# A change to a kernel

A Trainium2 kernel in raw Bass. Each change is traced through the code before it is run; then its result is given, and at the end why.

## The inputs

The reference program's inputs, by name, type and shape:

~~~text
x: float32 [1, 4096, 512]
ctx_1024: float32 [1, 3202, 512]
itok_BxS2_4_31999: int32 [1, 3202]
ctxb_2048x64: float32 [1, 3202, 64]
L0_xattn_A: float32 [64, 64]
L0_xattn_Bmat: float32 [512, 64]
L0_xattn_Cmat: float32 [64, 512]
L0_xattn_W_in: float32 [512, 512]
L0_xattn_b_in: float32 [512]
L0_xattn_W_qkv: float32 [1536, 512]
L0_xattn_b_qkv: float32 [1536]
L0_xattn_W_o: float32 [512, 512]
L0_xattn_b_o: float32 [512]
L0_xattn_W_prog: float32 [512, 64]
L0_xattn_b_prog: float32 [512]
L0_xattn_g1: float32 [512]
L0_xattn_beta1: float32 [512]
L0_xattn_g2: float32 [512]
L0_xattn_beta2: float32 [512]
~~~

## The kernel

This version passes the check below. Parts that the changes do not touch are left out, as marked.

~~~python
from contextlib import ExitStack
import concourse.bass as bass
from concourse import mybir
F32 = mybir.dt.float32
F32R = mybir.dt.float32r
I32 = mybir.dt.int32
ALU = mybir.AluOpType
ACT = mybir.ActivationFunctionType
AX_X = mybir.AxisListType.X
P = 128
T = 4096
KEYS = 3202
NT = -(-KEYS // P)
KPAD = NT * P
H = 512
FC = H // P
NH = 8
HD = H // NH
SD = 64
EPS = 1e-5
SCALE = HD ** -0.5
GT = 2
GW = GT * P
X_G = T // GW
C_G = KPAD // GW
NG = X_G + C_G
X_SLOTS = 8
QB = 512
QT = QB // P
PAIRS = NH // 2
BLOCKS = T // QB
UNITS = BLOCKS * PAIRS
NJ = NT // 2
PAD_SCORE = -2.0 ** 100
TAIL = 6 * QB
TAIL_N = KEYS - TAIL
NM = 6 * QT + 2
M_BEFORE = [[2 * j] for j in range(NJ - 1)] + [[25]]
M_MID = [[24] if j == 9 else [] for j in range(NJ)]
M_AFTER = [[2 * j + 1] for j in range(NJ - 1)] + [[]]
M_ORDER = [m for j in range(NJ) for m in M_BEFORE[j] + M_MID[j] + M_AFTER[j]]
D_TILES = [4, 8, 11, 14, 17, 20, 23]
P_TILES = [t for t in range(NT) if t not in D_TILES]
PT_SLOTS = 4
LCH = 16
NCH = T // LCH
TOL2 = 2.0 ** -38
MOD_LO = 96
def wait(eng, sem, value):
    if value > 0:
        eng.wait_ge(sem, value)
def projected(n):
    return 4 * (n + 1) if n < X_G else 4 * X_G + 6 * (n + 1 - X_G)
def x_slot(n):
    return n % X_SLOTS if n < NG - 1 else (NG - 1 - 4) % X_SLOTS
def x_before(n):
    return n - X_SLOTS if n < NG - 1 else n - 4
def x_turn(n):
    return sum(x_slot(m) == x_slot(n) for m in range(n + 1))
def added_by(n):
    u, t = divmod(n, NT)
    if t in D_TILES:
        return True, 16 * (len(D_TILES) * u + D_TILES.index(t) + 1)
    return False, len(P_TILES) * u + P_TILES.index(t) + 1
def build(nc, x, ctx, ctxb, w_qkv_t, w_o_t, w_in, bmat, w_prog_t, a_t, cmat, cols, bo_rows, b_prog, out):
    es = ExitStack()
    with es:
        base = -(-nc.sbuf_base // 32) * 32
        es.enter_context(nc.sbuf_tensor("arena", [P, 53200], F32))
        def at(name, shape, offset, dt=F32):
            return nc.alloc_sbuf_tensor_at(name, shape, dt, offset=base + 4 * offset)
        def sem(name):
            return es.enter_context(nc.semaphore(name))
        q_scratch = nc.dram_tensor("q_scratch", [BLOCKS, 2, PAIRS, P, QB], F32).ap()
        o_scratch = nc.dram_tensor("o_scratch", [BLOCKS, 2, PAIRS, P, QB], F32).ap()
        VV = PAIRS * 2 * KPAD
        RR = VV + NT * H
        kk = at("kk", [P, PAIRS, 2, KPAD], 0, F32R)
# ... lines 79 to 88 left out
        def xs(n):
            return x_slots[x_slot(n)]
        def wq(lo):
            return kk[:, 0, lo, 0:FC * H].rearrange("p (c n) -> p c n", c=FC)
        def q_stage(slot, lo):
            return kk[:, 1 + slot, lo, 0:FC * GW].rearrange("p (c k) -> p c k", c=FC)
        def n_part(slot, lo):
            return kk[:, :, lo, TAIL:KPAD] if slot else n0[:, lo]
        qh = [at("qh0", [P, QB], RR + 11264, F32R)] + [at(f"qh{i}", [P, QB], RR + QB * (i - 1), F32R) for i in (1, 2)]
        ql = [at(f"ql{i}", [P, QB], RR + 1024 + QB * i, F32R) for i in (0, 1)]
        sh = [at(f"sh{i}", [P, QB], RR + 2048 + QB * i, F32R) for i in (0, 1)]
        sums = at("sums", [P, PT_SLOTS + 3, 2 * QB], RR + 3072)
        acc0, pt, acc1, accp = sums[:, 0], sums[:, 1:1 + PT_SLOTS], sums[:, PT_SLOTS + 1], sums[:, PT_SLOTS + 2]
        ost = at("ost", [P, 2, QB], RR + 10240, F32R)
        mxp = at("mxp", [P, QT, HD + 1], RR + 11776)
        mx_part = at("mx_part", [P, QT, 2, 7], RR + 12040)
# ... lines 105 to 115 left out
        ones = at("ones", [P, HD], RR + 12864)
# ... lines 117 to 126 left out
        cu = small[0:SD, 30:31]
        pad = small[:, 31:32]
        bqkv = small[:, 32:44].rearrange("p (w c) -> p w c", w=3)
        wo_raw = at("wo_raw", [P, FC, H], 0)
        wo_hl = at("wo_hl", [P, 2, FC, H], 2048, F32R)
        og = at("og", [P, 2, 2, FC, GW], 6144, F32R)
        xb = at("xb", [P, 2, GT, H], 10240)
        bo = at("bo", [P, H], 12288)
        bvb = at("bvb", [P, FC, P], 12800)
        x1 = at("x1", [P, T // P, H], 13312)
        su = at("su", [P, T + LCH], 29696)
        nt = at("nt", [P, 2, FC, GW], 33816)
        xn = at("xn", [P, GT, H], 35864)
        work = at("work", [P, 1024], 36888)
        s_all = at("s_all", [P, T], 0)
        u_high = at("u_high", [P, T], RR + 8192)
        c1 = at("c1", [P, H], RR, F32R)
        c2 = at("c2", [P, H], RR + 512, F32R)
# ... lines 145 to 166 left out
        ps = es.enter_context(nc.psum_tensor("ps", [P, 8, 512], F32))
# ... lines 168 to 174 left out
        ln_step = sem("ln_step"); ln_ready = sem("ln_ready"); normed = sem("normed"); turned = sem("turned")
        n_hi = sem("n_hi"); n_ready = sem("n_ready"); proj_done = sem("proj_done")
        q_hi = sem("q_hi"); q_ready = sem("q_ready"); q_stored = [sem("q_stored_0"), sem("q_stored_1")]
        v_ready = sem("v_ready"); k_hi = sem("k_hi"); k_ready = sem("k_ready")
        qh_loaded = [sem(f"qh_loaded_{i}") for i in range(3)]; ql_loaded = [sem(f"ql_loaded_{i}") for i in range(2)]
        max_done = sem("max_done"); max_taken = sem("max_taken"); max_ready = sem("max_ready")
        max_turned = sem("max_turned"); shift_ready = sem("shift_ready")
        scored = sem("scored"); exped = sem("exped"); pv_done = sem("pv_done")
        added_d = sem("added_d"); added_p = sem("added_p"); summed = sem("summed"); sum_spread = sem("sum_spread")
        rden_ready = sem("rden_ready"); o_taken = sem("o_taken"); o_scaled = sem("o_scaled")
        o_hi = sem("o_hi"); o_lo = sem("o_lo"); o_stored = sem("o_stored")
        wo_loaded = sem("wo_loaded"); bo_loaded = sem("bo_loaded"); wo_hi = sem("wo_hi"); wo_lo = sem("wo_lo")
# ... lines 187 to 189 left out
        ln2_ready = sem("ln2_ready"); normed2 = sem("normed2"); n2_turned = sem("n2_turned"); n2t_ready = sem("n2t_ready")
# ... lines 191 to 199 left out
        def halves(ap):
            return ap.rearrange("p (c k) -> p c k", c=2)
        def scan_halves():
            return ((h, slice(h * NCH // 2, (h + 1) * NCH // 2)) for h in (0, 1))
        @block.sync
        def _(sp):
            def load_xs(n):
                wait(sp, turned, 2 * (x_before(n) + 1))
                src = x.rearrange("(g t p) f -> g p t f", p=P, t=GT)[n] if n < X_G \
                    else ctx.rearrange("(g t p) f -> g p t f", p=P, t=GT)[n - X_G]
                sp.dma_start(xs(n)[:, :, :], src).then_inc(xs_loaded[x_slot(n)], 16)
            def store_q(n):
                sp.wait_ge(q_ready, FC * (n + 1))
                b, half = n // 2, n % 2
                for lo in (0, 1):
                    sp.dma_start(q_scratch[b, lo].rearrange("c p k -> p c k")[:, :, half * GW:(half + 1) * GW],
                                 q_stage(n % 2, lo).bitcast(F32)).then_inc(q_stored[n % 2], 16)
            def load_qh(w):
                b, p = divmod(w, PAIRS)
                sp.dma_start(qh[w % 3][:, :].bitcast(F32), q_scratch[b, 0, p]).then_inc(qh_loaded[w % 3], 16)
            def load_ql(w):
                b, p = divmod(w, PAIRS)
                sp.dma_start(ql[w % 2][:, :].bitcast(F32), q_scratch[b, 1, p]).then_inc(ql_loaded[w % 2], 16)
            sp.dma_start(col[:, :, :], cols).then_inc(cols_loaded, 16)
            load_xs(0)
            sp.dma_start(w3[:, 0], w_qkv_t[:, 0]).then_inc(w_loaded[0], 16)
            for n in (1, 2, 3):
# ... lines 227 to 235 left out
            for n in range(X_SLOTS, NG):
# ... lines 237 to 239 left out
                if n == X_SLOTS + X_G + 1:
                    for half in (0, 1):
                        sp.wait_ge(q_stored[half], 32 * (X_G // 2))
                    load_qh(0)
            sp.wait_ge(proj_done, projected(NG - 1))
            load_ql(0)
            for w in (1, 2):
                load_qh(w)
            def store_o(u):
                b, p = divmod(u, PAIRS)
                sp.wait_ge(o_lo, u + 1)
                sp.dma_start(o_scratch[b].rearrange("l c p k -> c p l k")[p], ost[:, :, :].bitcast(F32)).then_inc(o_stored, 16)
            def load_og(d):
                for lo in (0, 1):
                    src = o_scratch[d // 2, lo].rearrange("c p k -> p c k")[:, :, (d % 2) * GW:(d % 2 + 1) * GW]
                    sp.dma_start(og[:, d % 2, lo].bitcast(F32), src).then_inc(og_loaded[d % 2], 16)
            def load_x2(d):
                sp.dma_start(xb[:, d % 2], x.rearrange("(g t p) f -> g p t f", p=P, t=GT)[d])\
                    .then_inc(x2_loaded[d % 2], 16)
            for u in range(UNITS):
                wait(sp, scored, NT * u)
                if u + 1 < UNITS:
                    load_ql(u + 1)
                if 0 < u < UNITS - 2:
                    load_qh(u + 2)
                if 0 < u < UNITS - 1:
                    store_o(u - 1)
                if u == UNITS - 1:
                    sp.dma_start(wo_raw[:, :, :], w_o_t).then_inc(wo_loaded, 16)
                    sp.dma_start(bo[:, :], bo_rows).then_inc(bo_loaded, 16)
                    for d in (0, 1):
                        load_x2(d)
                    store_o(u - 1)
                    sp.wait_ge(o_stored, 16 * (UNITS - 1))
                    for d in (0, 1):
                        load_og(d)
            sp.wait_ge(summed, 2 * UNITS)
            sp.wait_ge(pv_done, NT * UNITS)
            sp.dma_start(cb_sb[:, :, :], ctxb).then_inc(mod_loaded, 16)
            sp.dma_start(wp_sb[:, :], w_prog_t).then_inc(mod_loaded, 16)
# ... lines 280 to 290 left out
            for d in range(X_G):
                sp.wait_ge(f_added, GT * (d + 1))
                sp.dma_start(out.rearrange("(g t p) f -> g p t f", p=P, t=GT)[d],
                             x1[:, GT * d:GT * (d + 1), :]).then_inc(stored, 16)
            sp.wait_ge(stored, 16 * X_G)
        @block.gpsimd
        def _(pool):
            nc.gpsimd.memset(ident[:, :], 0.0).then_inc(consts, 1)
            pool.wait_ge(consts, 1)
            nc.gpsimd.affine_select(out=ident[:, :], in_=ident[:, :], compare_op=ALU.not_equal, fill=1.0,
                                    base=0, pattern=[[-1, P]], channel_multiplier=1).then_inc(consts, 1)
# ... lines 302 to 310 left out
            for w in (1, 2):
# ... lines 312 to 315 left out
                for c in range(FC):
                    pool.wait_ge(wkv_hi, FC * (w - 1) + (c + 1))
                    nc.gpsimd.tensor_tensor(wkv[:, w - 1, 1, c], w3[:, w, c], wkv[:, w - 1, 0, c].bitcast(F32),
                                            ALU.subtract).then_inc(wkv_lo, 1)
            pool.wait_ge(proj_done, projected(NG - 1))
            for slot in (0, 1):
                ins = nc.gpsimd.memset(sh[slot][:, :].bitcast(F32), 0.0)
            ins.then_inc(ones_set, 1)
            def add_tile(u, t):
                n = NT * u + t
                pool.wait_ge(exped, n + 1)
                if t == 0:
                    wait(pool, summed, 2 * u)
                    nc.gpsimd.tensor_copy(accp[:, :], pt[:, n % PT_SLOTS]).then_inc(added_p, 1)
                else:
                    pool.wait_ge(added_p, added_by(n)[1] - 1)
                    nc.gpsimd.tensor_tensor(accp[:, :], accp[:, :], pt[:, n % PT_SLOTS], ALU.add).then_inc(added_p, 1)
            def send_tile(u, t):
                n = NT * u + t
                pool.wait_ge(exped, n + 1)
                if t == D_TILES[0]:
                    wait(pool, summed, 2 * u)
                    nc.gpsimd.dma_start(acc1[:, :], pt[:, n % PT_SLOTS]).then_inc(added_d, 16)
                else:
                    pool.wait_ge(added_d, added_by(n)[1] - 16)
                    nc.gpsimd.dma_start(acc1[:, :], pt[:, n % PT_SLOTS], accum_op=ALU.add).then_inc(added_d, 16)
            def low_o(u):
                pool.wait_ge(o_hi, u + 1)
                nc.gpsimd.tensor_tensor(ost[:, 1], oraw[:, :], ost[:, 0].bitcast(F32), ALU.subtract).then_inc(o_lo, 1)
            for u in range(UNITS):
                for t in range(NT):
# ... lines 347 to 349 left out
                        add_tile(u, t)
                    if t == 22 and u > 0:
                        low_o(u - 1)
            low_o(UNITS - 1)
            pool.wait_ge(bo_ready, 1)
            for d in range(X_G):
                pool.wait_ge(x2_loaded[d % 2], 16 * (d // 2 + 1))
                for t in range(GT):
                    ins = nc.gpsimd.tensor_tensor(xb[:, d % 2, t], xb[:, d % 2, t], bo[:, :], ALU.add)
# ... lines 359 to 364 left out
        def _(act):
            def norm(n):
                act.wait_ge(ln_ready, n + 1)
                for t in range(GT):
                    ins = nc.scalar.activation(xs(n)[:, t], xs(n)[:, t], ACT.Identity,
                                               bias=nmr1[:, n // 2 % 2, n % 2 * GT + t:n % 2 * GT + t + 1],
                                               scale=ya1[:, n // 2 % 2, n % 2 * GT + t:n % 2 * GT + t + 1])
                ins.then_inc(normed, 1)
            def high_n(n):
                if n > 1:
                    act.wait_ge(proj_done, projected(n - 2))
                for k in (0, 1):
                    act.wait_ge(turned, 2 * n + (k + 1))
                    nc.scalar.activation(n_part(n % 2, 0)[:, 2 * k:2 * k + 2], halves(ps[:, k, :]), ACT.Copy)\
                        .then_inc(n_hi, 1)
# ... lines 380 to 387 left out
            def take_v(g, t):
                act.wait_ge(proj_done, projected(X_G + g - 1) + (1, 4)[t])
                nc.scalar.activation(v[:, GT * g + t], ps[:, 7, :], ACT.Copy).then_inc(v_ready, 1)
            def high_k(g, c):
                act.wait_ge(proj_done, projected(X_G + g - 1) + (2, 3, 5, 6)[c])
                nc.scalar.activation(kk[:, c, 0, g * GW:(g + 1) * GW], ps[:, 2 + c % 3, 0:GW], ACT.Identity,
                                     bias=bqkv[:, 1, c:c + 1]).then_inc(k_hi, 1)
# ... lines 395 to 426 left out
            def shift(w):
                act.wait_ge(max_turned, w + 1)
                if w == 0:
                    act.wait_ge(ones_set, 3)
                nc.scalar.activation(sh[w % 2][0:HD + 1, :], ps[0:HD + 1, 7, :], ACT.Copy, scale=-1.0)\
                    .then_inc(shift_ready, 1)
            def exp_tile(u, t):
                n = NT * u + t
                act.wait_ge(scored, n + 1)
                if n >= PT_SLOTS:
                    act.wait_ge(pv_done, n - PT_SLOTS + 1)
                    by_v, count = added_by(n - PT_SLOTS)
                    act.wait_ge(added_d if by_v else added_p, count)
                b = 2 * (t % 2)
                src = ps[:, b:b + 2, :].rearrange("p a k -> p (a k)")
                if t == NT - 1:
                    nc.scalar.activation(pt[:, n % PT_SLOTS], src, ACT.Exp, bias=pad[:, 0:1], scale=SCALE)\
                        .then_inc(exped, 1)
                else:
                    nc.scalar.activation(pt[:, n % PT_SLOTS], src, ACT.Exp, scale=SCALE).then_inc(exped, 1)
            def take_o(u):
                act.wait_ge(pv_done, NT * (u + 1))
                wait(act, o_lo, u)
                nc.scalar.activation(oraw[:, :], ps[:, 6, :], ACT.Copy).then_inc(o_taken, 1)
            def high_o(u):
                act.wait_ge(o_scaled, u + 1)
                wait(act, o_stored, 16 * u)
                nc.scalar.activation(ost[:, 0], oraw[:, :], ACT.Copy).then_inc(o_hi, 1)
# ... lines 455 to 471 left out
            def norm2(d):
                act.wait_ge(ln2_ready, d + 1)
                wait(act, n2_turned, 2 * d)
                for t in range(GT):
                    ins = nc.scalar.activation(xn[:, t], x1[:, GT * d + t], ACT.Identity,
                                               bias=nmr[:, d % 2, t:t + 1], scale=ya[:, d % 2, t:t + 1])
                ins.then_inc(normed2, 1)
            def take_n2(d):
                wait(act, u_done, d - 1)
                for k in (0, 1):
                    act.wait_ge(n2_turned, 2 * d + (k + 1))
                    nc.scalar.activation(nt[:, d % 2, 2 * k:2 * k + 2], halves(ps[:, 4 + k, :]), ACT.Copy)\
                        .then_inc(n2t_ready, 1)
            def take_u(d):
                act.wait_ge(u_done, d + 1)
                for out_ in (u_low, u_high[SD:2 * SD]):
                    ins = nc.scalar.activation(out_[:, d * GW:(d + 1) * GW], ps[0:SD, 6, 0:GW], ACT.Identity,
                                               bias=cu[:, 0:1])
                ins.then_inc(u_ready, 1)
# ... lines 491 to 523 left out
        def _(dve):
            steps = [0]
            def link(ins):
                steps[0] += 1
                ins.then_inc(ln_step, 1)
                dve.wait_ge(ln_step, steps[0])
# ... lines 530 to 541 left out
            def norm_stats(n, last):
                a = n % 2 * GT
                dve.wait_ge(xs_loaded[x_slot(n)], 16 * x_turn(n))
                for t in range(GT):
                    ins = nc.vector.bn_stats(stats1[:, a + t, :], xs(n)[:, t])
                if last:
                    link(ins)
# ... lines 549 to 557 left out
            def layernorm(slot, src, done):
                for t in range(GT):
                    ins = nc.vector.bn_stats(stats[:, t, :], src(t))
                link(ins)
                for t in range(GT):
                    ins = nc.vector.bn_aggr(mv[:, t, :], stats[:, t, :])
                link(ins)
                inverse_root(mv[:, :, 1], ve[:, :], yi[:, :], yb[:, :], ya[:, slot, :],
                             mv[:, :, 0], nmr[:, slot, :], done, 1)
            def low_n(n):
                for k in (0, 1):
                    dve.wait_ge(n_hi, 2 * n + (k + 1))
                    nc.vector.tensor_tensor(n_part(n % 2, 1)[:, 2 * k:2 * k + 2], halves(ps[:, k, :]),
                                            n_part(n % 2, 0)[:, 2 * k:2 * k + 2].bitcast(F32),
                                            ALU.subtract).then_inc(n_ready, 1)
            def low_q(n):
                for c in range(FC):
                    dve.wait_ge(q_hi, FC * n + (c + 1))
                    nc.vector.scalar_tensor_tensor(out=q_stage(n % 2, 1)[:, c], in0=ps[:, 2 + c, 0:GW],
                                                   scalar=bqkv[:, 0, c:c + 1],
                                                   in1=q_stage(n % 2, 0)[:, c].bitcast(F32),
                                                   op0=ALU.add, op1=ALU.subtract).then_inc(q_ready, 1)
            def low_k(g):
                for c in range(FC):
                    dve.wait_ge(k_hi, FC * g + (c + 1))
                    nc.vector.scalar_tensor_tensor(out=kk[:, c, 1, g * GW:(g + 1) * GW], in0=ps[:, 2 + c % 3, 0:GW],
                                                   scalar=bqkv[:, 1, c:c + 1],
                                                   in1=kk[:, c, 0, g * GW:(g + 1) * GW].bitcast(F32),
                                                   op0=ALU.add, op1=ALU.subtract).then_inc(k_ready, 1)
            def take_max(w, m, i):
                dve.wait_ge(max_done, NM * w + (i + 1))
                src = ps[:, 5:7, :] if w == 0 else ps[:, 4:6, :]
                if m < NM - 2:
                    nc.vector.tensor_reduce(mx_part[:, m % QT, :, m // QT], src, AX_X, ALU.max).then_inc(max_taken, 1)
                else:
                    a = 2 * (m - (NM - 2))
                    nc.vector.tensor_reduce(mx_part[:, a:a + 2, :, 6].rearrange("p q h -> p h q"),
                                            src[:, :, 0:2 * TAIL_N].rearrange("p h (q k) -> p h q k", q=2),
                                            AX_X, ALU.max).then_inc(max_taken, 1)
            def row_max(w):
                dve.wait_ge(max_taken, NM * (w + 1))
                wait(dve, max_turned, w)
                nc.vector.tensor_reduce(mxp[:, :, 0:HD + 1:HD], mx_part[:, :, :, :], AX_X, ALU.max).then_inc(max_ready, 1)
# ... lines 601 to 648 left out
            for m in range(2 * (C_G - 2), NM):
                take_max(0, m, m)
            row_max(0)
            def half(ap, h):
                return ap[:, :, h * QB:(h + 1) * QB].rearrange("p s k -> p k s")
            def total(u, h):
                dve.wait_ge(added_d, 16 * len(D_TILES) * (u + 1))
                dve.wait_ge(added_p, len(P_TILES) * (u + 1))
                nc.vector.tensor_reduce(acc0[:, h * QB:(h + 1) * QB], half(sums[:, PT_SLOTS + 1:], h), AX_X, ALU.add)\
                    .then_inc(summed, 1)
            def invert(u, i):
                dve.wait_ge(sum_spread, u + 1)
                c = slice(i * P, (i + 1) * P)
                nc.vector.reciprocal(ps[:, 7, c], ps[:, 7, c]).then_inc(rden_ready, 1)
            def scale_o(u):
                dve.wait_ge(rden_ready, 4 * (u + 1))
                dve.wait_ge(o_taken, u + 1)
                nc.vector.tensor_tensor(oraw[:, :], oraw[:, :], ps[:, 7, :], ALU.mult).then_inc(o_scaled, 1)
            def low_wo():
                dve.wait_ge(wo_hi, FC)
                for c in range(FC):
                    ins = nc.vector.tensor_tensor(wo_hl[:, 1, c], wo_raw[:, c], wo_hl[:, 0, c].bitcast(F32), ALU.subtract)
                ins.then_inc(wo_lo, 1)
            def between(u, j):
                a = 5 - u % 2
                if u > 0 and j == 1:
                    total(u - 1, 1)
                if u > 0 and j in (a, a + 1):
                    invert(u - 1, 2 * (j - a))
                if u > 0 and j == a + 4:
                    scale_o(u - 1)
            def behind(u, j):
                a = 5 - u % 2
                if u > 0 and j == 0:
                    total(u - 1, 0)
                if u > 0 and j in (a, a + 1):
                    invert(u - 1, 2 * (j - a) + 1)
            for u in range(UNITS):
                for j in range(NJ):
                    todo = M_BEFORE[j] + M_MID[j] + M_AFTER[j] if u + 1 < UNITS else []
# ... lines 689 to 700 left out
                    if u == UNITS - 1 and j == NJ - 1:
                        low_wo()
                        dve.wait_ge(bo_mm, 1)
                        dve.wait_ge(bo_loaded, 16)
                        nc.vector.tensor_tensor(bo[:, :], ps[:, 4, :], bo[:, :], ALU.add).then_inc(bo_ready, 1)
            for h in (0, 1):
                total(UNITS - 1, h)
            for i in range(4):
                invert(UNITS - 1, i)
            scale_o(UNITS - 1)
            def project(d):
                dve.wait_ge(xb_ready, d + 1)
                for t in range(GT):
                    dve.wait_ge(y_done, GT * d + (t + 1))
                    nc.vector.tensor_tensor(x1[:, GT * d + t, :], ps[:, 2 + t, :], xb[:, d % 2, t], ALU.add)\
                        .then_inc(x1_ready, 1)
                dve.wait_ge(x1_ready, GT * (d + 1))
                wait(dve, normed2, d - 1)
                layernorm(d % 2, lambda t: x1[:, GT * d + t, :], ln2_ready)
            for d in range(X_G):
                project(d)
                if d == 0:
# ... lines 723 to 763 left out
            for d in range(X_G):
                for t in range(GT):
                    dve.wait_ge(f_done, GT * d + (t + 1))
                    nc.vector.tensor_tensor(x1[:, GT * d + t, :], ps[:, 4 + 2 * (d % 2) + t, :],
                                            x1[:, GT * d + t, :], ALU.add).then_inc(f_added, 1)
        @block.tensor
        def _(pe):
            mm = nc.tensor.matmul
            PASSES = [(k, a, b) for k in range(FC) for a, b in ((0, 0), (0, 1), (1, 0))]
# ... lines 773 to 781 left out
            def bias(w):
                pe.wait_ge(w_loaded[w], 16)
                for m in range(FC):
                    for k in range(FC):
                        ins = mm(ps[:, 7, FC * w + m:FC * w + m + 1], w3[:, w, k, m * P:(m + 1) * P], be1[:, k:k + 1],
                                 start=(k == 0), stop=(k == FC - 1))
                ins.then_inc(bias_mm, 1)
# ... lines 789 to 796 left out
            def project_v(n, t):
                g = n - X_G
                wait(pe, v_ready, GT * g + t)
                for i, (k, a, b) in enumerate(PASSES):
                    ins = mm(ps[:, 7, :], n_part(n % 2, a)[:, k, t * P:(t + 1) * P], wkv[:, 1, b, k],
                             start=(i == 0), stop=(i == len(PASSES) - 1))
                ins.then_inc(proj_done, 1)
            def project_k(n, c):
                g = n - X_G
                if g == 0 and c < 3:
                    pe.wait_ge(q_ready, FC * (X_G - 1) + (c + 1))
                wait(pe, k_ready, FC * g + 1 if c == 3 else FC * (g - 1) + (4, 2, 3)[c])
                for i, (k, a, b) in enumerate(PASSES):
                    ins = mm(ps[:, 2 + c % 3, 0:GW], wkv[:, 0, a, k, c * P:(c + 1) * P], n_part(n % 2, b)[:, k],
                             start=(i == 0), stop=(i == len(PASSES) - 1))
                ins.then_inc(proj_done, 1)
            def maxima(w, m, i):
                wait(pe, max_taken, NM * w + i)
                if i == 0:
                    pe.wait_ge(qh_loaded[w % 3], 16 * (w // 3 + 1))
                p, q = w % PAIRS, qh[w % 3]
                for h in (0, 1):
                    r = slice(HD * h, HD * (h + 1))
                    bank = 5 + h if w == 0 else 4 + h
                    if m < NM - 2:
                        a = QB * (m // QT)
                        ins = mm(ps[:, bank, :], q[r, (m % QT) * P:(m % QT + 1) * P], kk[r, p, 0, a:a + QB],
                                 start=True, stop=True)
                    else:
                        for i in (0, 1):
                            qt = 2 * (m - (NM - 2)) + i
                            ins = mm(ps[:, bank, i * TAIL_N:(i + 1) * TAIL_N], q[r, qt * P:(qt + 1) * P],
                                     kk[r, p, 0, TAIL:KEYS], start=True, stop=True)
                ins.then_inc(max_done, 1)
            def turn_max(w):
                pe.wait_ge(max_ready, w + 1)
                wait(pe, o_scaled, w - 1)
                for q in range(QT):
                    ins = nc.tensor.transpose(ps[0:HD + 1, 7, q * P:(q + 1) * P], mxp[:, q, :], ident[:, :])
                ins.then_inc(max_turned, 1)
# ... lines 837 to 840 left out
            for n in range(NG):
# ... lines 842 to 865 left out
                else:
# ... lines 867 to 873 left out
                    project_k(n, 0)
                    project_k(n, 1)
                    if g >= 2:
                        wait(pe, k_ready, FC * (2 * ((g - 2) // 2) + 1) + 1)
                        maxima(0, 2 * (g - 2), 2 * (g - 2))
                    project_v(n, 1)
                    project_k(n, 2)
                    project_k(n, 3)
                    if g >= 2:
                        maxima(0, 2 * (g - 2) + 1, 2 * (g - 2) + 1)
            for m in range(2 * (C_G - 2), NM):
                if m == NM - 2:
                    pe.wait_ge(k_ready, FC * (C_G - 1) + 1)
                maxima(0, m, m)
            pe.wait_ge(k_ready, FC * C_G)
            pe.wait_ge(v_ready, GT * C_G)
            turn_max(0)
            pe.wait_ge(ones_set, 2)
            def scores(u, t):
                n, p = NT * u + t, u % PAIRS
                if t == 0:
                    pe.wait_ge(shift_ready, u + 1)
                    pe.wait_ge(qh_loaded[u % 3], 16 * (u // 3 + 1))
                    pe.wait_ge(ql_loaded[u % 2], 16 * (u // 2 + 1))
                wait(pe, exped, n - 1)
                b, key = 2 * (t % 2), slice(t * P, (t + 1) * P)
                rows = (slice(0, HD), slice(HD, 2 * HD))
                for h, r in enumerate(rows):
                    mm(ps[:, b + h, :], kk[r, p, 0, key], qh[u % 3][r, :], start=True, stop=False)
                for h, r in enumerate(rows):
                    mm(ps[:, b + h, :], kk[r, p, 1, key], qh[u % 3][r, :], start=False, stop=False)
                for h, r in enumerate(rows):
                    mm(ps[:, b + h, :], kk[r, p, 0, key], ql[u % 2][r, :], start=False, stop=False)
                for h, r in enumerate(rows):
                    ins = mm(ps[:, b + h, :], ones_row[r, :], sh[u % 2][r, :], start=False, stop=True)
                ins.then_inc(scored, 1)
            def pv(u, t):
                n, p = NT * u + t, u % PAIRS
                if t == 0:
                    wait(pe, o_taken, u)
                pe.wait_ge(exped, n + 1)
                for h in (0, 1):
                    f = P * p + HD * h
                    ins = mm(ps[HD * h:HD * (h + 1), 6, :], v[:, t, f:f + HD], pt[:, n % PT_SLOTS, h * QB:(h + 1) * QB],
                             start=(t == 0), stop=(t == NT - 1))
                ins.then_inc(pv_done, 1)
            def spread_sum(u):
                pe.wait_ge(summed, 2 * (u + 1))
                if u + 1 < UNITS:
                    pe.wait_ge(shift_ready, u + 2)
                for h in (0, 1):
                    ins = mm(ps[HD * h:HD * (h + 1), 7, :], ones[:, :], acc0[:, h * QB:(h + 1) * QB], start=True, stop=True)
                ins.then_inc(sum_spread, 1)
            def bias_o():
                pe.wait_ge(bvb_ready, 1)
                pe.wait_ge(wo_loaded, 16)
                pe.wait_ge(max_taken, NM * UNITS)
                for k in range(FC):
                    ins = mm(ps[:, 4, :], bvb[:, k, :], wo_raw[:, k, :], start=(k == 0), stop=(k == FC - 1))
                ins.then_inc(bo_mm, 1)
            for u in range(UNITS):
                ahead = u + 1 < UNITS
                for j in range(NJ):
# ... lines 937 to 952 left out
                    elif u > 0:
                        pv(u - 1, NT - 2)
                        pv(u - 1, NT - 1)
                    if j == 2 and u > 0:
                        spread_sum(u - 1)
                    if j == 10 and not ahead:
                        bias_o()
# ... lines 960 to 962 left out
            def project(d, t):
                pe.wait_ge(og_loaded[d % 2], 32 * (d // 2 + 1))
                wait(pe, x1_ready, GT * (d - 1) + (t + 1))
                rows = slice(t * P, (t + 1) * P)
                for i, (k, a, b) in enumerate(PASSES):
                    ins = mm(ps[:, 2 + t, :], og[:, d % 2, a, k, rows], wo_hl[:, b, k],
                             start=(i == 0), stop=(i == len(PASSES) - 1))
                ins.then_inc(y_done, 1)
# ... lines 971 to 979 left out
            def finish(d):
                pe.wait_ge(n2t_ready, 2 * (d + 1))
                wait(pe, u_ready, d)
                for k in range(FC):
                    ins = mm(ps[0:SD, 6, 0:GW], w_u[:, k, :], nt[:, d % 2, k, :], start=(k == 0), stop=(k == FC - 1))
                ins.then_inc(u_done, 1)
# ... lines 986 to 1032 left out
def kernel(**inputs):
# ... lines 1034 to 1037 left out
    def column(a):
        return a.reshape(FC, P).T
    def padded(a):
        return np.concatenate([a, np.zeros((KPAD - KEYS, a.shape[1]), a.dtype)], axis=0)
# ... lines 1042 to 1060 left out
    args = [nc.dram_tensor(k, list(a.shape), mybir.dt.from_np(a.dtype), kind="ExternalInput").ap()
            for k, a in arrays.items()]
    out = nc.dram_tensor("out", [T, H], F32, kind="ExternalOutput").ap()
# ... lines 1064 to 1067 left out
~~~

## The check

Each version is built for the chip and then run in the instruction-level simulator with its race detector on. The run must end, and the outputs must be finite and agree with the reference within bounds. A version can fail by a data race, a semaphore race, a deadlock, NaN or inf, wrong values, a read of memory that it has not written, or a refusal by the build. The simulator fills memory that was never written with NaN and refuses most reads of bytes that still belong to an earlier tile.

## Change 1, to the kernel above

~~~diff
--- before.py
+++ after.py
@@ -35,13 +35,15 @@
 TAIL = 6 * QB
 TAIL_N = KEYS - TAIL
 NM = 6 * QT + 2
-M_BEFORE = [[2 * j] for j in range(NJ - 1)] + [[25]]
-M_MID = [[24] if j == 9 else [] for j in range(NJ)]
+M_BEFORE = [[2 * j] for j in range(NJ - 1)] + [[24]]
+M_MID = [[] for j in range(NJ - 1)] + [[25]]
 M_AFTER = [[2 * j + 1] for j in range(NJ - 1)] + [[]]
 M_ORDER = [m for j in range(NJ) for m in M_BEFORE[j] + M_MID[j] + M_AFTER[j]]
-D_TILES = [4, 8, 11, 14, 17, 20, 23]
+PAIR_ORDER = [2, 3, 0, 1]
+K_PARTS = 4
+D_TILES = [2, 5, 8, 11, 13, 16, 19, 21, 24]
 P_TILES = [t for t in range(NT) if t not in D_TILES]
-PT_SLOTS = 4
+PT_SLOTS = 7
 LCH = 16
 NCH = T // LCH
 TOL2 = 2.0 ** -38
@@ -57,10 +59,14 @@
     return n - X_SLOTS if n < NG - 1 else n - 4
 def x_turn(n):
     return sum(x_slot(m) == x_slot(n) for m in range(n + 1))
+def unit(w):
+    return w % BLOCKS, PAIR_ORDER[w // BLOCKS]
+def k_slot(w):
+    return PAIRS - 2 + w // BLOCKS % 2
 def added_by(n):
     u, t = divmod(n, NT)
     if t in D_TILES:
-        return True, 16 * (len(D_TILES) * u + D_TILES.index(t) + 1)
+        return True, 16 * ((len(D_TILES) + 1) * u + D_TILES.index(t) + 1)
     return False, len(P_TILES) * u + P_TILES.index(t) + 1
 def build(nc, x, ctx, ctxb, w_qkv_t, w_o_t, w_in, bmat, w_prog_t, a_t, cmat, cols, bo_rows, b_prog, out):
     es = ExitStack()
@@ -72,6 +78,7 @@
         def sem(name):
             return es.enter_context(nc.semaphore(name))
         q_scratch = nc.dram_tensor("q_scratch", [BLOCKS, 2, PAIRS, P, QB], F32).ap()
+        k_scratch = nc.dram_tensor("k_scratch", [2, P, 2, KPAD], F32).ap()
         o_scratch = nc.dram_tensor("o_scratch", [BLOCKS, 2, PAIRS, P, QB], F32).ap()
         VV = PAIRS * 2 * KPAD
         RR = VV + NT * H
@@ -97,8 +104,10 @@
         qh = [at("qh0", [P, QB], RR + 11264, F32R)] + [at(f"qh{i}", [P, QB], RR + QB * (i - 1), F32R) for i in (1, 2)]
         ql = [at(f"ql{i}", [P, QB], RR + 1024 + QB * i, F32R) for i in (0, 1)]
         sh = [at(f"sh{i}", [P, QB], RR + 2048 + QB * i, F32R) for i in (0, 1)]
-        sums = at("sums", [P, PT_SLOTS + 3, 2 * QB], RR + 3072)
-        acc0, pt, acc1, accp = sums[:, 0], sums[:, 1:1 + PT_SLOTS], sums[:, PT_SLOTS + 1], sums[:, PT_SLOTS + 2]
+        pt = [at(f"pt{i}", [P, 2 * QB], RR + 3072 + 2 * QB * i) for i in range(4)] \
+            + [at(f"pt{i}", [P, 2 * QB], 2 * QB * (i - 4)) for i in (4, 5, 6)]
+        accp = [at(f"accp{i}", [P, 2 * QB], RR + 7168 + 2 * QB * i) for i in (0, 1)]
+        accd = [at("accd0", [P, 2 * QB], RR + 9216), at("accd1", [P, 2 * QB], 3072)]
         ost = at("ost", [P, 2, QB], RR + 10240, F32R)
         mxp = at("mxp", [P, QT, HD + 1], RR + 11776)
         mx_part = at("mx_part", [P, QT, 2, 7], RR + 12040)
@@ -127,18 +136,21 @@
         cu = small[0:SD, 30:31]
         pad = small[:, 31:32]
         bqkv = small[:, 32:44].rearrange("p (w c) -> p w c", w=3)
-        wo_raw = at("wo_raw", [P, FC, H], 0)
-        wo_hl = at("wo_hl", [P, 2, FC, H], 2048, F32R)
-        og = at("og", [P, 2, 2, FC, GW], 6144, F32R)
-        xb = at("xb", [P, 2, GT, H], 10240)
-        bo = at("bo", [P, H], 12288)
-        bvb = at("bvb", [P, FC, P], 12800)
-        x1 = at("x1", [P, T // P, H], 13312)
-        su = at("su", [P, T + LCH], 29696)
-        nt = at("nt", [P, 2, FC, GW], 33816)
-        xn = at("xn", [P, GT, H], 35864)
-        work = at("work", [P, 1024], 36888)
-        s_all = at("s_all", [P, T], 0)
+        wo_raw = at("wo_raw", [P, FC, H], 6656)
+        wo_hl = at("wo_hl", [P, 2, FC, H], 8704, F32R)
+        og = at("og", [P, 2, 2, FC, GW], 12800, F32R)
+        xb = at("xb", [P, 2, GT, H], 16896)
+        bo = at("bo", [P, H], 18944)
+        bvb = at("bvb", [P, FC, P], 19456)
+        x1_first = at("x1_first", [P, 6 * GT, H], 0)
+        x1_rest = at("x1_rest", [P, T // P - 6 * GT, H], 19968)
+        su = at("su", [P, T + LCH], 30208)
+        nt = at("nt", [P, 2, FC, GW], 34320)
+        xn = at("xn", [P, GT, H], 36368)
+        work = at("work", [P, 1024], 37392)
+        s_all = at("s_all", [P, T], 6656)
+        def x1(d):
+            return x1_first[:, GT * d:GT * (d + 1)] if d < 6 else x1_rest[:, GT * (d - 6):GT * (d - 5)]
         u_high = at("u_high", [P, T], RR + 8192)
         c1 = at("c1", [P, H], RR, F32R)
         c2 = at("c2", [P, H], RR + 512, F32R)
@@ -175,12 +187,13 @@
         ln_step = sem("ln_step"); ln_ready = sem("ln_ready"); normed = sem("normed"); turned = sem("turned")
         n_hi = sem("n_hi"); n_ready = sem("n_ready"); proj_done = sem("proj_done")
         q_hi = sem("q_hi"); q_ready = sem("q_ready"); q_stored = [sem("q_stored_0"), sem("q_stored_1")]
+        k_stored = sem("k_stored"); k_loaded = sem("k_loaded")
         v_ready = sem("v_ready"); k_hi = sem("k_hi"); k_ready = sem("k_ready")
         qh_loaded = [sem(f"qh_loaded_{i}") for i in range(3)]; ql_loaded = [sem(f"ql_loaded_{i}") for i in range(2)]
         max_done = sem("max_done"); max_taken = sem("max_taken"); max_ready = sem("max_ready")
         max_turned = sem("max_turned"); shift_ready = sem("shift_ready")
         scored = sem("scored"); exped = sem("exped"); pv_done = sem("pv_done")
-        added_d = sem("added_d"); added_p = sem("added_p"); summed = sem("summed"); sum_spread = sem("sum_spread")
+        added_d = sem("added_d"); added_p = sem("added_p"); sum_spread = sem("sum_spread")
         rden_ready = sem("rden_ready"); o_taken = sem("o_taken"); o_scaled = sem("o_scaled")
         o_hi = sem("o_hi"); o_lo = sem("o_lo"); o_stored = sem("o_stored")
         wo_loaded = sem("wo_loaded"); bo_loaded = sem("bo_loaded"); wo_hi = sem("wo_hi"); wo_lo = sem("wo_lo")
@@ -215,11 +228,20 @@
                     sp.dma_start(q_scratch[b, lo].rearrange("c p k -> p c k")[:, :, half * GW:(half + 1) * GW],
                                  q_stage(n % 2, lo).bitcast(F32)).then_inc(q_stored[n % 2], 16)
             def load_qh(w):
-                b, p = divmod(w, PAIRS)
+                b, p = unit(w)
                 sp.dma_start(qh[w % 3][:, :].bitcast(F32), q_scratch[b, 0, p]).then_inc(qh_loaded[w % 3], 16)
             def load_ql(w):
-                b, p = divmod(w, PAIRS)
+                b, p = unit(w)
                 sp.dma_start(ql[w % 2][:, :].bitcast(F32), q_scratch[b, 1, p]).then_inc(ql_loaded[w % 2], 16)
+            def store_k(g):
+                for p in (0, 1):
+                    sp.wait_ge(k_ready, FC * g + (p + 1))
+                    keys = slice(g * GW, (g + 1) * GW)
+                    sp.dma_start(k_scratch[p][:, :, keys], kk[:, p, :, keys].bitcast(F32)).then_inc(k_stored, 16)
+            def load_k(pi, part):
+                sp.wait_ge(k_stored, 32 * C_G)
+                keys = slice(part * KPAD // K_PARTS, (part + 1) * KPAD // K_PARTS)
+                sp.dma_start(kk[:, pi, :, keys].bitcast(F32), k_scratch[PAIR_ORDER[pi]][:, :, keys]).then_inc(k_loaded, 16)
             sp.dma_start(col[:, :, :], cols).then_inc(cols_loaded, 16)
             load_xs(0)
             sp.dma_start(w3[:, 0], w_qkv_t[:, 0]).then_inc(w_loaded[0], 16)
@@ -241,12 +263,17 @@
                     for half in (0, 1):
                         sp.wait_ge(q_stored[half], 32 * (X_G // 2))
                     load_qh(0)
+                if n - X_SLOTS - 1 >= X_G:
+                    store_k(n - X_SLOTS - 1 - X_G)
+            for g in range(NG - X_SLOTS - 1 - X_G, C_G - 1):
+                store_k(g)
             sp.wait_ge(proj_done, projected(NG - 1))
             load_ql(0)
             for w in (1, 2):
                 load_qh(w)
+            store_k(C_G - 1)
             def store_o(u):
-                b, p = divmod(u, PAIRS)
+                b, p = unit(u)
                 sp.wait_ge(o_lo, u + 1)
                 sp.dma_start(o_scratch[b].rearrange("l c p k -> c p l k")[p], ost[:, :, :].bitcast(F32)).then_inc(o_stored, 16)
             def load_og(d):
@@ -262,6 +289,9 @@
                     load_ql(u + 1)
                 if 0 < u < UNITS - 2:
                     load_qh(u + 2)
+                pi, part = u // BLOCKS + 1, u % BLOCKS
+                if 2 <= pi < PAIRS and part < K_PARTS:
+                    load_k(pi, part)
                 if 0 < u < UNITS - 1:
                     store_o(u - 1)
                 if u == UNITS - 1:
@@ -273,7 +303,7 @@
                     sp.wait_ge(o_stored, 16 * (UNITS - 1))
                     for d in (0, 1):
                         load_og(d)
-            sp.wait_ge(summed, 2 * UNITS)
+            sp.wait_ge(sum_spread, UNITS)
             sp.wait_ge(pv_done, NT * UNITS)
             sp.dma_start(cb_sb[:, :, :], ctxb).then_inc(mod_loaded, 16)
             sp.dma_start(wp_sb[:, :], w_prog_t).then_inc(mod_loaded, 16)
@@ -291,7 +321,7 @@
             for d in range(X_G):
                 sp.wait_ge(f_added, GT * (d + 1))
                 sp.dma_start(out.rearrange("(g t p) f -> g p t f", p=P, t=GT)[d],
-                             x1[:, GT * d:GT * (d + 1), :]).then_inc(stored, 16)
+                             x1(d)).then_inc(stored, 16)
             sp.wait_ge(stored, 16 * X_G)
         @block.gpsimd
         def _(pool):
@@ -322,23 +352,27 @@
                 ins = nc.gpsimd.memset(sh[slot][:, :].bitcast(F32), 0.0)
             ins.then_inc(ones_set, 1)
             def add_tile(u, t):
-                n = NT * u + t
+                n, acc = NT * u + t, accp[u % 2]
                 pool.wait_ge(exped, n + 1)
                 if t == 0:
-                    wait(pool, summed, 2 * u)
-                    nc.gpsimd.tensor_copy(accp[:, :], pt[:, n % PT_SLOTS]).then_inc(added_p, 1)
+                    wait(pool, added_d, 16 * (len(D_TILES) + 1) * (u - 1))
+                    nc.gpsimd.tensor_copy(acc[:, :], pt[n % PT_SLOTS][:, :]).then_inc(added_p, 1)
                 else:
                     pool.wait_ge(added_p, added_by(n)[1] - 1)
-                    nc.gpsimd.tensor_tensor(accp[:, :], accp[:, :], pt[:, n % PT_SLOTS], ALU.add).then_inc(added_p, 1)
+                    nc.gpsimd.tensor_tensor(acc[:, :], acc[:, :], pt[n % PT_SLOTS][:, :], ALU.add).then_inc(added_p, 1)
             def send_tile(u, t):
-                n = NT * u + t
+                n, acc = NT * u + t, accd[u % 2]
                 pool.wait_ge(exped, n + 1)
                 if t == D_TILES[0]:
-                    wait(pool, summed, 2 * u)
-                    nc.gpsimd.dma_start(acc1[:, :], pt[:, n % PT_SLOTS]).then_inc(added_d, 16)
+                    wait(pool, sum_spread, u - 1)
+                    nc.gpsimd.dma_start(acc[:, :], pt[n % PT_SLOTS][:, :]).then_inc(added_d, 16)
                 else:
                     pool.wait_ge(added_d, added_by(n)[1] - 16)
-                    nc.gpsimd.dma_start(acc1[:, :], pt[:, n % PT_SLOTS], accum_op=ALU.add).then_inc(added_d, 16)
+                    nc.gpsimd.dma_start(acc[:, :], pt[n % PT_SLOTS][:, :], accum_op=ALU.add).then_inc(added_d, 16)
+            def send_sum(u):
+                pool.wait_ge(added_p, len(P_TILES) * (u + 1))
+                pool.wait_ge(added_d, 16 * ((len(D_TILES) + 1) * (u + 1) - 1))
+                nc.gpsimd.dma_start(accd[u % 2][:, :], accp[u % 2][:, :], accum_op=ALU.add).then_inc(added_d, 16)
             def low_o(u):
                 pool.wait_ge(o_hi, u + 1)
                 nc.gpsimd.tensor_tensor(ost[:, 1], oraw[:, :], ost[:, 0].bitcast(F32), ALU.subtract).then_inc(o_lo, 1)
@@ -350,6 +384,7 @@
                         add_tile(u, t)
                     if t == 22 and u > 0:
                         low_o(u - 1)
+                send_sum(u)
             low_o(UNITS - 1)
             pool.wait_ge(bo_ready, 1)
             for d in range(X_G):
@@ -435,15 +470,17 @@
                 act.wait_ge(scored, n + 1)
                 if n >= PT_SLOTS:
                     act.wait_ge(pv_done, n - PT_SLOTS + 1)
-                    by_v, count = added_by(n - PT_SLOTS)
-                    act.wait_ge(added_d if by_v else added_p, count)
+                    by_d, count = added_by(n - PT_SLOTS)
+                    act.wait_ge(added_d if by_d else added_p, count)
+                elif n >= 4:
+                    act.wait_ge(k_stored, 32 * C_G)
                 b = 2 * (t % 2)
                 src = ps[:, b:b + 2, :].rearrange("p a k -> p (a k)")
                 if t == NT - 1:
-                    nc.scalar.activation(pt[:, n % PT_SLOTS], src, ACT.Exp, bias=pad[:, 0:1], scale=SCALE)\
+                    nc.scalar.activation(pt[n % PT_SLOTS][:, :], src, ACT.Exp, bias=pad[:, 0:1], scale=SCALE)\
                         .then_inc(exped, 1)
                 else:
-                    nc.scalar.activation(pt[:, n % PT_SLOTS], src, ACT.Exp, scale=SCALE).then_inc(exped, 1)
+                    nc.scalar.activation(pt[n % PT_SLOTS][:, :], src, ACT.Exp, scale=SCALE).then_inc(exped, 1)
             def take_o(u):
                 act.wait_ge(pv_done, NT * (u + 1))
                 wait(act, o_lo, u)
@@ -473,7 +510,7 @@
                 act.wait_ge(ln2_ready, d + 1)
                 wait(act, n2_turned, 2 * d)
                 for t in range(GT):
-                    ins = nc.scalar.activation(xn[:, t], x1[:, GT * d + t], ACT.Identity,
+                    ins = nc.scalar.activation(xn[:, t], x1(d)[:, t], ACT.Identity,
                                                bias=nmr[:, d % 2, t:t + 1], scale=ya[:, d % 2, t:t + 1])
                 ins.then_inc(normed2, 1)
             def take_n2(d):
@@ -649,13 +686,6 @@
             for m in range(2 * (C_G - 2), NM):
                 take_max(0, m, m)
             row_max(0)
-            def half(ap, h):
-                return ap[:, :, h * QB:(h + 1) * QB].rearrange("p s k -> p k s")
-            def total(u, h):
-                dve.wait_ge(added_d, 16 * len(D_TILES) * (u + 1))
-                dve.wait_ge(added_p, len(P_TILES) * (u + 1))
-                nc.vector.tensor_reduce(acc0[:, h * QB:(h + 1) * QB], half(sums[:, PT_SLOTS + 1:], h), AX_X, ALU.add)\
-                    .then_inc(summed, 1)
             def invert(u, i):
                 dve.wait_ge(sum_spread, u + 1)
                 c = slice(i * P, (i + 1) * P)
@@ -670,19 +700,13 @@
                     ins = nc.vector.tensor_tensor(wo_hl[:, 1, c], wo_raw[:, c], wo_hl[:, 0, c].bitcast(F32), ALU.subtract)
                 ins.then_inc(wo_lo, 1)
             def between(u, j):
-                a = 5 - u % 2
-                if u > 0 and j == 1:
-                    total(u - 1, 1)
-                if u > 0 and j in (a, a + 1):
-                    invert(u - 1, 2 * (j - a))
-                if u > 0 and j == a + 4:
+                if u > 0 and j in (4, 5):
+                    invert(u - 1, 2 * (j - 4))
+                if u > 0 and j == 6:
                     scale_o(u - 1)
             def behind(u, j):
-                a = 5 - u % 2
-                if u > 0 and j == 0:
-                    total(u - 1, 0)
-                if u > 0 and j in (a, a + 1):
-                    invert(u - 1, 2 * (j - a) + 1)
+                if u > 0 and j in (4, 5):
+                    invert(u - 1, 2 * (j - 4) + 1)
             for u in range(UNITS):
                 for j in range(NJ):
                     todo = M_BEFORE[j] + M_MID[j] + M_AFTER[j] if u + 1 < UNITS else []
@@ -703,8 +727,6 @@
                         dve.wait_ge(bo_mm, 1)
                         dve.wait_ge(bo_loaded, 16)
                         nc.vector.tensor_tensor(bo[:, :], ps[:, 4, :], bo[:, :], ALU.add).then_inc(bo_ready, 1)
-            for h in (0, 1):
-                total(UNITS - 1, h)
             for i in range(4):
                 invert(UNITS - 1, i)
             scale_o(UNITS - 1)
@@ -712,11 +734,11 @@
                 dve.wait_ge(xb_ready, d + 1)
                 for t in range(GT):
                     dve.wait_ge(y_done, GT * d + (t + 1))
-                    nc.vector.tensor_tensor(x1[:, GT * d + t, :], ps[:, 2 + t, :], xb[:, d % 2, t], ALU.add)\
+                    nc.vector.tensor_tensor(x1(d)[:, t, :], ps[:, 2 + t, :], xb[:, d % 2, t], ALU.add)\
                         .then_inc(x1_ready, 1)
                 dve.wait_ge(x1_ready, GT * (d + 1))
                 wait(dve, normed2, d - 1)
-                layernorm(d % 2, lambda t: x1[:, GT * d + t, :], ln2_ready)
+                layernorm(d % 2, lambda t: x1(d)[:, t, :], ln2_ready)
             for d in range(X_G):
                 project(d)
                 if d == 0:
@@ -764,8 +786,8 @@
             for d in range(X_G):
                 for t in range(GT):
                     dve.wait_ge(f_done, GT * d + (t + 1))
-                    nc.vector.tensor_tensor(x1[:, GT * d + t, :], ps[:, 4 + 2 * (d % 2) + t, :],
-                                            x1[:, GT * d + t, :], ALU.add).then_inc(f_added, 1)
+                    nc.vector.tensor_tensor(x1(d)[:, t, :], ps[:, 4 + 2 * (d % 2) + t, :],
+                                            x1(d)[:, t, :], ALU.add).then_inc(f_added, 1)
         @block.tensor
         def _(pe):
             mm = nc.tensor.matmul
@@ -814,7 +836,9 @@
                 wait(pe, max_taken, NM * w + i)
                 if i == 0:
                     pe.wait_ge(qh_loaded[w % 3], 16 * (w // 3 + 1))
-                p, q = w % PAIRS, qh[w % 3]
+                if i == 0 and w % BLOCKS == 0 and w // BLOCKS >= 2:
+                    pe.wait_ge(k_loaded, 16 * K_PARTS * (w // BLOCKS - 1))
+                p, q = k_slot(w), qh[w % 3]
                 for h in (0, 1):
                     r = slice(HD * h, HD * (h + 1))
                     bank = 5 + h if w == 0 else 4 + h
@@ -874,7 +898,7 @@
                     project_k(n, 0)
                     project_k(n, 1)
                     if g >= 2:
-                        wait(pe, k_ready, FC * (2 * ((g - 2) // 2) + 1) + 1)
+                        wait(pe, k_ready, FC * (2 * ((g - 2) // 2) + 1) + PAIR_ORDER[0] + 1)
                         maxima(0, 2 * (g - 2), 2 * (g - 2))
                     project_v(n, 1)
                     project_k(n, 2)
@@ -883,14 +907,14 @@
                         maxima(0, 2 * (g - 2) + 1, 2 * (g - 2) + 1)
             for m in range(2 * (C_G - 2), NM):
                 if m == NM - 2:
-                    pe.wait_ge(k_ready, FC * (C_G - 1) + 1)
+                    pe.wait_ge(k_ready, FC * (C_G - 1) + PAIR_ORDER[0] + 1)
                 maxima(0, m, m)
             pe.wait_ge(k_ready, FC * C_G)
             pe.wait_ge(v_ready, GT * C_G)
             turn_max(0)
             pe.wait_ge(ones_set, 2)
             def scores(u, t):
-                n, p = NT * u + t, u % PAIRS
+                n, p = NT * u + t, k_slot(u)
                 if t == 0:
                     pe.wait_ge(shift_ready, u + 1)
                     pe.wait_ge(qh_loaded[u % 3], 16 * (u // 3 + 1))
@@ -908,21 +932,21 @@
                     ins = mm(ps[:, b + h, :], ones_row[r, :], sh[u % 2][r, :], start=False, stop=True)
                 ins.then_inc(scored, 1)
             def pv(u, t):
-                n, p = NT * u + t, u % PAIRS
+                n, p = NT * u + t, unit(u)[1]
                 if t == 0:
                     wait(pe, o_taken, u)
                 pe.wait_ge(exped, n + 1)
                 for h in (0, 1):
                     f = P * p + HD * h
-                    ins = mm(ps[HD * h:HD * (h + 1), 6, :], v[:, t, f:f + HD], pt[:, n % PT_SLOTS, h * QB:(h + 1) * QB],
+                    ins = mm(ps[HD * h:HD * (h + 1), 6, :], v[:, t, f:f + HD], pt[n % PT_SLOTS][:, h * QB:(h + 1) * QB],
                              start=(t == 0), stop=(t == NT - 1))
                 ins.then_inc(pv_done, 1)
             def spread_sum(u):
-                pe.wait_ge(summed, 2 * (u + 1))
+                pe.wait_ge(added_d, 16 * (len(D_TILES) + 1) * (u + 1))
                 if u + 1 < UNITS:
                     pe.wait_ge(shift_ready, u + 2)
                 for h in (0, 1):
-                    ins = mm(ps[HD * h:HD * (h + 1), 7, :], ones[:, :], acc0[:, h * QB:(h + 1) * QB], start=True, stop=True)
+                    ins = mm(ps[HD * h:HD * (h + 1), 7, :], ones[:, :], accd[u % 2][:, h * QB:(h + 1) * QB], start=True, stop=True)
                 ins.then_inc(sum_spread, 1)
             def bias_o():
                 pe.wait_ge(bvb_ready, 1)
@@ -953,7 +977,7 @@
                     elif u > 0:
                         pv(u - 1, NT - 2)
                         pv(u - 1, NT - 1)
-                    if j == 2 and u > 0:
+                    if j == 3 and u > 0:
                         spread_sum(u - 1)
                     if j == 10 and not ahead:
                         bias_o()
~~~

### Trace

1. The diff in order.
- Constants: the tail maxima m=24 and m=25 move to j=12; PAIR_ORDER and K_PARTS are new; D_TILES grows from 7 to 9; PT_SLOTS from 4 to 7.
- `unit`, `k_slot` and `added_by` (D stride now 10 per unit).
- `k_scratch` in DRAM.
- `sums` splits into pt0-3, pt4-6 (offset 0), `accp` x2 and `accd` x2 (accd1 at 3072).
- The tail buffers move up to 6656 and beyond; x1 is split.
- Semaphores: k_stored and k_loaded added, summed dropped.
- SP: `store_k`, `load_k`, and the end wait becomes sum_spread.
- Pool: double accumulators and `send_sum`.
- ACT: `exp_tile` waits and pt indexing; norm2 reads x1(d).
- DVE: `total` removed, invert/scale_o moved, x1(d).
- PE: k slots, k_loaded, spread_sum from `accd`, at j==3.

2. Sizes. KPAD=3328, so one pair of kk is 6656 words. Pair 0 is 0-6656, pair 1 6656-13312, pair 2 13312-19968, pair 3 19968-26624. v is 26624-39936 and RR=39936. The old sums ran RR+3072 to RR+10240. pt0-3 end at RR+7168, accp at RR+9216, accd0 at RR+10240: the same span. pt4-6 take 0-3072 and accd1 3072-4096, all in pair 0.

3. Do pt4-6 overwrite K of pair 0 before it is saved? `store_k(g)` waits `FC * g + (p + 1)` on k_ready. DVE gives that increment only after k_hi, so both parts of pair p are written. C_G=13 groups by 2 stores by 16 is 416 = `32 * C_G`. For n=4, 5, 6 `exp_tile` waits k_stored 416. The first write of accd1, send_tile(1,2), waits exped 29, after those exps. 416 is the final total, so no partial mix of stores can meet it. Closed.

4. Can SP stall on store_k? At n=25 `load_qh(0)` precedes store_k(0). Later loads wait behind store_k(g) for g=0..3 only, whose K needs groups 16..19, already loaded. g=4..11 follow the x loads, and store_k(12) follows load_ql(0). No cycle shows in the printed lines.

5. K slots. Units 0-7 use pair 2 in slot 2; 8-15 pair 3 in slot 3; 16-23 slot 2 holding pair 0; 24-31 slot 3 holding pair 1. At u=8 SP has waited scored 208, so all slot 2 reads by units 0-7 are over, and `load_k(2, 0)` reads PAIR_ORDER[2]=0. Parts 0-3 go out at u=8..11. maxima(16) waits k_loaded 64, and maxima(24) waits 128. The second set is issued only after scored 416, past maxima(16). Each wait is met by a full set. pv takes `unit(u)[1]`, the true pair of v, and store_o writes that same pair. Closed.

6. Tail buffers. wo_raw, wo_hl and part of og lie in pair 1, whose stores SP saw complete in load_k. The rest of og, xb, bo and bvb lie in slot 2, last read by unit 23, while those loads start at u=31. x1_rest spans 19968-30208, su ends at 34320, nt 36368, xn 37392, work 38416: below RR. x1_first is 0-6144, over pt4-6 and accd1. DVE writes it after inverting unit 31, which needs sum_spread 32. load_og(0) and (1) need block 0; unit 31 is block 7, pair 1, so the first 31 stores cover them.

7. Maxima order. M_ORDER is now 0..25. The PE and DVE lines placing MID are left out. In mx_part m=24 and m=25 write separate q columns, so values do not depend on order.

8. Bank 7 order. turn_max(u), shift(u), spread_sum(u-1) at j=3, invert at j=4 and 5, scale_o at j=6, then turn_max(u+1) waiting o_scaled u. Each step is earlier in program than its consumer. Matmul operands and the fp32 accumulating DMA on the Pool queue suit their engines, as the Trainium skill's DMA page ties accumulation to GpSimd.

9. accp and accd reuse. add_tile(u,0) waits added_d `16 * 10 * (u - 1)`, covering send_sum(u-2), which read accp[u%2]. send_tile(u,2) waits sum_spread u-1, covering spread_sum(u-2)'s read of accd[u%2]. Buffers are guarded if the counts mean what they say.

10. Do the added_d counts mean that? The removed `total` went together with `wait(pool, summed, 2 * u)` before the first send of the next unit; that wait held the next unit's D sends until all D sends of the last were consumed. Take unit 0. Nine sends bring added_d to 144; send_sum(0) waits 144 and issues the tenth, to reach 160. Pool goes on: add_tile(1,0) waits `added_d` 0, a no-op; add_tile(1,1) waits added_p only; send_tile(1,2) waits exped 29 and sum_spread 0, then issues a DMA that also adds 16 to added_d. Nothing in that list waits for 160.

11. Does exped 29 imply 160? exp_tile(1,2), n=28, waits for tile 21: by D, count 16*(7+1)=128. Score tiles up to 28 run at j=0 and 1 of unit 1, before spread_sum(0) at j==3. So no. The two DMAs may both be in flight.

12. The consumer: spread_sum(0) waits `added_d` 160. With send_sum(0) partly done, say 10 of its 16 increments, six from send_tile(1,2) reach 160. PE then reads accd[0] while send_sum(0) still writes it. The Trainium skill's DMA page gives this: engines finish independently, and two in-flight DMAs sharing a semaphore let the later one's early completions fill the count. Being on one queue does not order completion. For u=16, spread_sum(15) waits 2560 while send_tile(16,2) is free to issue, as its sum_spread wait is 15, meaning unit 14. The last unit has no later send, so only its own wait is clean.

13. Other added_d waits: send_tile(1,5) waits 176, which needs both DMAs, so it is sound. Step 12's wait is the ambiguous one, for every unit but the last.

14. Forecast. Memory reuse, K staging and the tail closed. The outstanding fault is the added_d wait of 160(u+1), which increments of send_sum(u) and send_tile(u+1, 2) can both meet. That reads as a semaphore race, with a data race on accd as its consequence. A deadlock in the left-out maxima placement is a smaller doubt.

Verdict before the run: it fails with a semaphore race (chance of passing: 14 in 100).

### Result

The version failed with a semaphore race.

~~~text
SemaphoreRace: PE (I-14583) waits for semaphore $155 added_d >= 160, which can be met by Pool (I-701) (incremented it to 160) and also by Pool (I-701) (incremented it to 160), Pool (I-708) (incremented it to 176), Pool (I-717) (incremented it to 192): on hardware the wait may pass after either.
~~~

## Trying a fix

Step 12 found this: the wait for 160 is `spread_sum(0)`, I-701 is `send_sum(0)`, and I-708 and I-717 fit `send_tile(1, 2)` and `send_tile(1, 5)`, counting to 176 and 192. The first send of a unit must wait for the previous unit's full count.

~~~diff
--- before.py
+++ after.py
@@ -366,4 +366,5 @@
                 if t == D_TILES[0]:
                     wait(pool, sum_spread, u - 1)
+                    wait(pool, added_d, 16 * (len(D_TILES) + 1) * u)
                     nc.gpsimd.dma_start(acc[:, :], pt[n % PT_SLOTS][:, :]).then_inc(added_d, 16)
                 else:
~~~

Before unit u's first send, Pool now waits for 160u, so every later increment follows those that `spread_sum(u - 1)` counts. `send_sum(u - 1)` is already issued and needs nothing later, so the wait closes no cycle. The other printed waits on `added_d` stay chained. Remaining doubts are a fault behind the first: the left-out placement of maxima 24 and 25, and the left-out buffers of the tail. Chance of passing: 78 in 100.

The patched version passed the check.

The run confirms that with the new wait the check passes; the patched version was not run on a chip. It cures the fault: `send_tile(u, 2)` follows the full count of unit u-1. It gives up the overlap of that send with `send_sum(u - 1)`. "The first send of a unit must wait" is too strong: a second semaphore for `send_sum`, waited on by `spread_sum` and `add_tile(u, 0)`, with `added_d` counting nine sends a unit, should also do; that was not run.

## Why change 1 failed

An increment that a wait did not count is safe when it is ordered after that wait, or after the increments that the wait counted. The message states the fault; the Trainium skill's DMA page gives the harm, since the engines of two DMAs in flight fill one count. A chip can thus sum wrong denominators. In the first kernel `wait(pool, summed, 2 * u)` kept the next unit's first send behind `total`.

The trace in hindsight. The forecast was right, and steps 10 to 12 decided it. Three steps are false in a detail. Step 1 says "tail maxima m=24 and m=25 move to j=12", but the old `M_BEFORE` already held 25 at j=12; only 24 changes trips, from j=9. Step 4 has later loads wait behind `store_k(g)` for g=0..3, but `store_k(3)` ends the loop's last pass, n=28, so the x loads likely wait behind g=0..2 only. Step 10 says that `add_tile(1, 1)` "waits added_p only", but it also waits for `exped` 28; its conclusion stands.

Step 4 (x loads), step 5 (when the maxima run), step 6 (what writes `bvb`, and when), step 8, step 10 (Pool's dispatch) and step 11 (score tiles by j) lean on left-out lines. Step 14's doubt about a deadlock in the maxima placement is settled for the simulator, since the patched version keeps that placement.

To carry over. When a change removes a wait that kept the next round's increments off a shared semaphore, check whether one of them is now ordered neither after the earlier round's wait nor after the increments that this wait counts.
